# Reordering the seven fast-multiply products of the gate projection, with their accumulation, sum staging and sign steps

A Trainium2 kernel in raw Bass, reviewed for correctness before it was run.

## The reference

~~~python
import numpy as np
import jax
import jax.numpy as jnp
def _softmax(x, axis=-1):
    return jax.nn.softmax(x, axis=axis)
def _gelu(x):
    return jax.nn.gelu(x, approximate=True)
def _silu(x):
    return jax.nn.silu(x)
def _sigmoid(x):
    return jax.nn.sigmoid(x)
def _layernorm(x, axis=-1, eps=1e-05):
    m = jnp.mean(x, axis=axis, keepdims=True)
    v = jnp.var(x, axis=axis, keepdims=True)
    return (x - m) / jnp.sqrt(v + eps)
def _scatter_add(tgt, idx, src, axis=0):
    return tgt.at[idx].add(src)
def _segment_sum(src, seg, n):
    return jax.ops.segment_sum(src, seg, n)
kernel_name = 'mk_prb_d1_jaxref_r4_38bd3c'
def setup_inputs(seed: int=0):
    np.random.seed(seed)
    _w = jnp.asarray
    def _L0_attn_setup():
        import jax, jax.numpy as jnp
        import numpy as np
        K_FACTOR = 0.5
        key = jax.random.key(seed)
        k1, k2, k3, k4 = jax.random.split(key, 4)
        B, S, H, I = (1, 512, 1024, 2752)
        x = jax.random.normal(k1, (B, S, H), dtype=jnp.float32)
        w_gate = jax.random.normal(k2, (I, H), dtype=jnp.float32) * 0.02
        w_up = jax.random.normal(k3, (I, H), dtype=jnp.float32) * 0.02
        w_down = jax.random.normal(k4, (H, I), dtype=jnp.float32) * 0.02
        return {'x': x, 'w_gate': w_gate, 'w_up': w_up, 'w_down': w_down}
    _L0_attn_in = _L0_attn_setup()
    def _L0_ffn_setup():
        import jax, jax.numpy as jnp
        import numpy as np
        HID, INT, LAT, NE, K = (1024, 2048, 512, 8, 2)
        LN_EPS = 1e-05
        def _layernorm(x, gamma, beta):
            mu = jnp.mean(x, axis=-1, keepdims=True)
            var = jnp.var(x, axis=-1, keepdims=True)
            return (x - mu) * jax.lax.rsqrt(var + LN_EPS) * gamma + beta
        key = jax.random.key(seed)
        ks = jax.random.split(key, 8)
        s = lambda d: 1.0 / np.sqrt(d)
        return {'hidden_states': jax.random.normal(ks[0], (4, 512, HID), jnp.float32), 'gate_w': jax.random.normal(ks[1], (HID, NE), jnp.float32) * s(HID), 'up_w': jax.random.normal(ks[2], (HID, INT), jnp.float32) * s(HID), 'down_w': jax.random.normal(ks[3], (INT, HID), jnp.float32) * s(INT), 'fc1_w': jax.random.normal(ks[4], (HID, LAT), jnp.float32) * s(HID), 'fc2_w': jax.random.normal(ks[5], (LAT, HID), jnp.float32) * s(LAT), 'expert_w': jax.random.normal(ks[6], (LAT, LAT), jnp.float32), 'ln_gamma': jnp.ones((HID,), jnp.float32), 'ln_beta': jnp.zeros((HID,), jnp.float32)}
    _L0_ffn_in = _L0_ffn_setup()
    _d = {'L0_attn_x': _L0_attn_in['x'], 'L0_attn_w_gate': _L0_attn_in['w_gate'], 'L0_attn_w_up': _L0_attn_in['w_up'], 'L0_attn_w_down': _L0_attn_in['w_down'], 'L0_ffn_gate_w': _L0_ffn_in['gate_w'], 'L0_ffn_up_w': _L0_ffn_in['up_w'], 'L0_ffn_down_w': _L0_ffn_in['down_w'], 'L0_ffn_fc1_w': _L0_ffn_in['fc1_w'], 'L0_ffn_fc2_w': _L0_ffn_in['fc2_w'], 'L0_ffn_expert_w': _L0_ffn_in['expert_w'], 'L0_ffn_ln_gamma': _L0_ffn_in['ln_gamma'], 'L0_ffn_ln_beta': _L0_ffn_in['ln_beta']}
    _x0 = _d['L0_attn_x']
    _d['L0_attn_x'] = jax.random.normal(jax.random.fold_in(jax.random.key(seed), 1), (4, 512, 1024), dtype=_x0.dtype)
    del _x0
    return _d
def reference(L0_attn_x, L0_attn_w_gate, L0_attn_w_up, L0_attn_w_down, L0_ffn_gate_w, L0_ffn_up_w, L0_ffn_down_w, L0_ffn_fc1_w, L0_ffn_fc2_w, L0_ffn_expert_w, L0_ffn_ln_gamma, L0_ffn_ln_beta):
    def _L0_attn_ref(x, w_gate, w_up, w_down):
        import jax, jax.numpy as jnp
        import numpy as np
        K_FACTOR = 0.5
        s = jax.nn.silu(jnp.einsum('bsh,ih->bsi', x, w_gate))
        B, S, I = s.shape
        k = int(K_FACTOR * I)
        _, idx = jax.lax.top_k(-jnp.abs(s), k)
        flat = s.reshape(B * S, I)
        rows = jnp.arange(B * S)[:, None]
        flat = flat.at[rows, idx.reshape(B * S, k)].set(0.0)
        s = flat.reshape(B, S, I)
        s = s * jnp.einsum('bsh,ih->bsi', x, w_up)
        return jnp.einsum('bsi,hi->bsh', s, w_down)
    def _L0_ffn_ref(hidden_states, gate_w, up_w, down_w, fc1_w, fc2_w, expert_w, ln_gamma, ln_beta):
        import jax, jax.numpy as jnp
        import numpy as np
        HID, INT, LAT, NE, K = (1024, 2048, 512, 8, 2)
        LN_EPS = 1e-05
        def _layernorm(x, gamma, beta):
            mu = jnp.mean(x, axis=-1, keepdims=True)
            var = jnp.var(x, axis=-1, keepdims=True)
            return (x - mu) * jax.lax.rsqrt(var + LN_EPS) * gamma + beta
        logits = jnp.einsum('bsh,he->bse', hidden_states, gate_w)
        routing_weights, selected_experts = jax.lax.top_k(logits, K)
        h = jax.nn.relu(jnp.einsum('bsh,hi->bsi', hidden_states, up_w)) ** 2
        shared_out = jnp.einsum('bsi,ih->bsh', h, down_w)
        x_latent = jnp.einsum('bsh,hl->bsl', hidden_states, fc1_w)
        expert_out = jnp.einsum('bsl,lm->bsm', x_latent, expert_w)
        moe_out = expert_out * jnp.sum(routing_weights, axis=-1, keepdims=True)
        routed_out = jnp.einsum('bsl,lh->bsh', moe_out, fc2_w)
        return _layernorm(shared_out + routed_out, ln_gamma, ln_beta)
    x = L0_attn_x
    xn = _layernorm(x, axis=-1)
    x = x + _L0_attn_ref(xn, L0_attn_w_gate, L0_attn_w_up, L0_attn_w_down) + _L0_ffn_ref(xn, L0_ffn_gate_w, L0_ffn_up_w, L0_ffn_down_w, L0_ffn_fc1_w, L0_ffn_fc2_w, L0_ffn_expert_w, L0_ffn_ln_gamma, L0_ffn_ln_beta)
    return x
_drawn_inputs = setup_inputs
def setup_inputs(seed=0):
    import zlib
    import numpy as np
    out = dict(_drawn_inputs(seed))
    spreads = {'L0_ffn_ln_gamma': (1.0, 0.2), 'L0_ffn_ln_beta': (0.0, 0.1)}
    factors = {}
    for name, (base, spread) in spreads.items():
        noise = np.random.default_rng([zlib.crc32(name.encode()), seed]).standard_normal(out[name].shape)
        drawn = base * np.exp(spread * noise) if base else spread * noise
        out[name] = jnp.asarray(drawn.astype(out[name].dtype))
    for name, factor in factors.items():
        out[name] = (out[name] * factor).astype(out[name].dtype)
    return out
~~~

## The kernel before

This version passed the check below.

Parts that the change does not touch are left out, as marked.

~~~python
from collections import namedtuple
from contextlib import ExitStack
import numpy as np
import concourse.bass as bass
from concourse import mybir
F32 = mybir.dt.float32
F32R = mybir.dt.float32r
I32 = mybir.dt.int32
U8 = mybir.dt.uint8
BF16 = mybir.dt.bfloat16
I16 = mybir.dt.int16
ALU = mybir.AluOpType
ACT = mybir.ActivationFunctionType
AX = mybir.AxisListType
P = 128
N = 512
TOKENS, HID = 2048, 1024
GATED, SHARED, LATENT, EXPERTS = 2752, 2048, 512, 8
KEPT = GATED - GATED // 2
EPS = 1e-5
TILES = N // P
BLOCKS = TOKENS // N
HK = HID // P
HALF = HK // 2
LK = LATENT // P
GK = -(-GATED // P)
LAST = GATED - (GK - 1) * P
PAD = P - LAST
assert PAD == LAST
GC = -(-GATED // N)
TAIL = GATED - (GC - 1) * N
SC = SHARED // N
RING = 6
EXTRA = 4
RAW = 4
LAG = 4
BITS = 31
FAST = 2
PRODUCTS = ["A11 B11", "S2 T2", "A12 B21", "S3 T3", "S1 T1", "A22 T4", "S4 B22"]
PRODUCT_BANK = [[0, 2, 4, 6, 0, 2, 4], [6, 0, 2, 0, 2, 4, 6]]
FAST_LAG = 6
VECTOR_LO = "S1 T1"
Granule = namedtuple("Granule", "step k key tiles opens closes source")
_rest = [(("gate", c), HK) for c in range(2 * FAST, GC)]
_rest += [(("latent", 0), HK), (("hidden", 0), HK), (("hidden", 1), HK),
          (("routed", 0), LK), (("routed", 1), LK), (("shared", 0), HK), (("shared", 1), HK),
          (("hidden", 2), HK), (("hidden", 3), HK), (("up", GC - 2), HK), (("shared", 2), HK), (("shared", 3), HK)]
_rest += [(("up", c), HK) for c in range(GC - 2)]
_rest += [(("out", 0), GK), (("out", 1), GK)]
SET = {("gate", c): c % 2 for c in range(2 * FAST)}
SET.update({name: s % 2 for s, (name, n) in enumerate(_rest)})
GROUPS = [GC - 2, GC - 1, *range(GC - 2)]
CHUNKS = [c for g in GROUPS for c in range(4 * g, min(4 * g + 4, GK))]
def _first_pair(p):
    found = []
    for n in range(4 * HALF):
        c, k = 2 * p + n % 4 // 2, n // 4 + n % 2 * HALF
        found.append(Granule(("pair", p), n, ("gate", c), range(TILES), k == 0, n // 4 == HALF - 1 and n % 2 == 1,
                             (("gate", c), k)))
    return found
def _fast_pair(p):
    found = []
    for q, product in enumerate(PRODUCTS):
        right = product.split()[1]
        for k in range(HALF):
            if right[0] == "T":
                source = ("mixed", p, k, int(right[1]) - 1)
            else:
                source = (("gate", 2 * p + int(right[2]) - 1), k + HALF * (int(right[1]) - 1))
            found.append(Granule(("fast", p), HALF * q + k, ("fast", p, q), range(2), k == 0, k == HALF - 1, source))
    return found
class Plan:
    def __init__(self, later):
        self.later = later
        found = [g for p in range(FAST) for g in (_fast_pair(p) if later else _first_pair(p))]
        for name, n in _rest:
            found += [Granule(name, k, name, range(TILES), k == 0, k == n - 1, (name, k)) for k in range(n)]
# ... lines 78 to 86 left out
        self.read_at = {end[key] + LAG: key for key in end if key[0] in ("gate", "latent", "routed", "shared")}
        self.read_up_at = {end[("up", g)] + (2 if g == GROUPS[-1] else LAG): ("up", g) for g in range(GC - 1)}
        self.search_at = {end[("gate", GC - 1)] + LAG + 1 + 3 * k: k for k in range(BITS)}
        self.search_from, self.search_end = min(self.search_at), max(self.search_at) + 3
        self.mask_at = {max(self.search_end + 1 + i, end[("up", g)] + LAG + 1 if g < GC - 1 else 0): g
                        for i, g in enumerate(GROUPS[:-1])}
        self.mask_at[out0 + 3] = GROUPS[-1]
        self.gated_at = {out0 - TURN_LEAD + c: c for c in range(GK)}
        self.turned_at = {out0 - TURN_LEAD + 3 + c: c for c in range(AHEAD)}
        self.turned_at.update({out0 + c: c for c in range(AHEAD, GK)})
        assert len(self.mask_at) == GC
        self.read_hidden_at = {end[("hidden", i)] + LAG: ("hidden", i) for i in range(SC)}
        self.hidden_at = {end[("hidden", i)] + LAG + 1 + 2 * t: (i, t) for i in range(SC) for t in range(TILES)}
# ... lines 100 to 104 left out
        if later:
            self.fast_at = {end[("fast", p, q)] + FAST_LAG: (p, q) for p in range(FAST) for q in range(len(PRODUCTS))}
            self.signs_at = {end[("fast", p, q)] + FAST_LAG + 3: (p, q) for p in range(FAST) for q in (5, 6)}
TURN_AFTER = [5, 9, 13, 17]
AHEAD = 4
TURN_LEAD = 5
PLANS = [Plan(b > 0) for b in range(BLOCKS)]
FIRST_PLAN = PLANS[0]
STREAM = [(b, m) for b in range(BLOCKS) for m in range(PLANS[b].count)]
AT = {bm: g for g, bm in enumerate(STREAM)}
FIRST = [("token", 0), ("token", 1), ("weights", 0), ("token", 2), ("token", 3), ("weights", 1)]
# ... lines 116 to 119 left out
FIRST_FILLS = _m
FIRST_USES = [2, 2, 2, 2, 2, 2, 2, 2]
# ... lines 122 to 136 left out
def tokens_after(b, m):
    k = m - PLANS[b].out1
    return TURN_AFTER.index(k) if k in TURN_AFTER and b + 1 < BLOCKS else None
FILLED, USE, USED = {}, {}, []
_uses, _used = list(FIRST_USES), 0
# ... lines 142 to 166 left out
HIGH_FROM = {"latent": 0, "hidden": LK, "turn": LK + SC * TILES, "token": LK + SC * TILES + GK}
HIGHS = LK + SC * TILES + GK + 2 * TILES
def highs(b, kind, n):
    return 2 * TILES + b * HIGHS + HIGH_FROM[kind] + n
NV = TILES // 2
NS = TILES - NV
VECTOR_TILES, SCALAR_TILES = range(NV), range(NV, TILES)
SQUARE_LAG = 2
GPSIMD_HI = list(range(FIRST_PLAN.search_from, FIRST_PLAN.out0))
def scalar_his(m):
    return sum(1 for x in range(m + 1) if x not in GPSIMD_HI)
SLOT, BEFORE, LOADS = [], [], []
_last, _loads, _next = {}, [0] * (RING + EXTRA), 0
for _g, (_b, _m) in enumerate(STREAM):
    _fast = PLANS[_b].granules[_m].step[0] == "fast"
    if _fast and _m == 0:
        _order = [(_next + i) % RING for i in range(RING)] + list(range(RING, RING + EXTRA))
        _last.update({_s: _g - 1 for _s in range(RING, RING + EXTRA)})
# ... lines 185 to 194 left out
    LOADS.append(_loads[_s])
SOURCE_AT = {_g.source: _m for _m, _g in enumerate(FIRST_PLAN.granules)}
LOADED_AGAIN = {_g.source for _g in PLANS[-1].granules}
STORES, RAW_SLOT, RAW_BEFORE, RAW_LOADS = [], [], [], []
_stores, _last, _raws = [0] * RING, {}, [0] * (2 * RAW)
for _m, _g in enumerate(FIRST_PLAN.granules):
    _stores[SLOT[_m]] += _g.source in LOADED_AGAIN
    STORES.append(_stores[SLOT[_m]])
    _s = _m % (2 * RAW) if _g.step[0] == "pair" else _m % RAW
    RAW_SLOT.append(_s)
    RAW_BEFORE.append(_last.get(_s))
    _last[_s] = _m
    _raws[_s] += 1
    RAW_LOADS.append(_raws[_s])
MIXES = FAST * HALF
MIXED, POOL_LO, VECTOR_LOS = [], [], []
_pool, _vector = 0, 0
for _b, _m in STREAM:
    _g = PLANS[_b].granules[_m]
    if _g.source[0] == "mixed":
        if PRODUCTS[_g.key[2]] == VECTOR_LO:
            _vector += 1
        else:
            _pool += 1
    MIXED.append(_pool + _vector)
    POOL_LO.append(_pool)
    VECTOR_LOS.append(_vector)
SUM_ORDER = [(1, 0), (1, 1), (2, 0), (2, 1), (3, 0), (3, 1), (4, 0), (4, 1)]
SUMS_HI_AT = {8: 3, 10: 4}
SUMS_LO_AT = {8: 3, 16: 4}
def sum_count(b, i, j):
    return len(SUM_ORDER) * (b - 1) + SUM_ORDER.index((i, j)) + 1
MAG_STEPS = (GC - 1) + 4
def searched(k):
    return 1 + k * (2 + NV)
SEARCHES = searched(BITS) + TILES + 4
def program(nc, x, w_gate, w_up, w_down, up_w, down_w, fc1_w, expert_w, fc2_w, gamma, beta, routed_w, y):
    ctx = ExitStack()
    with ctx:
        def sb(name, shape, dt):
            return ctx.enter_context(nc.sbuf_tensor(name, shape, dt))
        def over(name, shape, dt, offset):
            return nc.alloc_sbuf_tensor_at(name, shape, dt, offset=offset)
        def sem(name):
            return ctx.enter_context(nc.semaphore(name))
        split_w = nc.dram_tensor("split_w", (FIRST_PLAN.count, P, 2, N), F32, kind="Internal").ap()
        mixed_w = nc.dram_tensor("mixed_w", (MIXES, 4, P, N), F32, kind="Internal").ap()
        size = GK * TILES * P * 4
        acc_at = -(-nc.sbuf_base // 32) * 32
        a_at = acc_at + TILES * HID * 4
        u_at = a_at + size
        rows_at = u_at + size
        raw_at = rows_at + 2 * HID * 4
        signs_at = raw_at + RAW * N * 4
        sb("regions", [P, (signs_at + GK * TILES * P - acc_at) // 4], F32)
        acc = over("acc", [P, TILES, HID], F32, acc_at)
        rows = over("rows", [P, 2, HID], F32, rows_at)
# ... lines 252 to 300 left out
        banks = [ctx.enter_context(nc.psum_tensor(f"bank{i}", [P, N], F32)) for i in range(8)]
# ... lines 302 to 312 left out
        sums_lo = sem("sums_lo")
        fast_silu = sem("fast_silu")
        rows_loaded = [sem(f"rows_loaded{i}") for i in range(2)]
        consts_loaded = sem("consts_loaded")
# ... lines 317 to 324 left out
        silu_done = sem("silu_done")
        signs_done = sem("signs_done")
        mag_ready = sem("mag_ready")
        route_ready = sem("route_ready")
# ... lines 329 to 482 left out
        def _(pool):
# ... lines 484 to 504 left out
            for b in range(BLOCKS):
                plan = PLANS[b]
                for m in range(plan.count):
                    g = AT[b, m]
                    if b == 0:
                        width = width_of(plan.granules[m])
                        words, hi, lo = raw_of(m)[:, 0:width], slot_of(g)[:, 0, 0:width], slot_of(g)[:, 1, 0:width]
                        if m in GPSIMD_HI:
                            raw_here(pool, m)
                            slot_free(pool, g)
                            pool.tensor_scalar(hi, words, 1.0, 1.0, ALU.mult, ALU.mult).then_inc(gpsimd_hi, 1)
                            pool.wait_ge(gpsimd_hi, GPSIMD_HI.index(m) + 1)
                        else:
                            pool.wait_ge(hi_ready, scalar_his(m))
                        pool.tensor_tensor(lo, words, hi, ALU.subtract).then_inc(lo_ready, 1)
                    elif POOL_LO[g] > POOL_LO[g - 1]:
                        pool.wait_ge(mixed_hi, MIXED[g])
                        pool.tensor_tensor(slot_of(g)[:, 1, :], slot_of(g)[:, 1, :].bitcast(F32), slot_of(g)[:, 0, :],
                                           ALU.subtract).then_inc(pool_lo, 1)
                    if b and m in SUMS_LO_AT:
                        for j in range(2):
                            sum_lo(b, SUMS_LO_AT[m], j)
                    if m - SQUARE_LAG in plan.hidden_at:
                        i, t = plan.hidden_at[m - SQUARE_LAG]
# ... lines 529 to 532 left out
                    if m in plan.gated_at:
                        c = CHUNKS[plan.gated_at[m]]
                        pool.wait_ge(masked, (b * GC + GROUPS.index(c // 4) + 1) * TILES)
                        if c == GK - 1:
                            pool.tensor_tensor(prod[:, c, :, LAST:P], prod[:, c, :, 0:LAST], mag[:, c, :, 0:LAST],
# ... lines 538 to 547 left out
        def _(act):
# ... lines 549 to 562 left out
            def turn_tokens(t, fills, b):
                for h in range(2):
                    bank = banks[2 * (t % 2) + h][:, :].rearrange("p (k n) -> p k n", n=P)
                    act.wait_ge(bank_filled, fills[h])
                    if b and t < 2:
                        act.activation((a11, a12)[h][t][:, :, :], bank, ACT.Copy).then_inc(copied, 1)
                    if b and t >= 2 and h == 1:
                        if t == 3:
                            act.wait_ge(summed, 8 * (b - 1) + 1)
                        act.activation(a22[:, :, :], bank, ACT.Copy).then_inc(copied, 1)
                    act.activation(tok[0][:, h * HALF:(h + 1) * HALF, t * P:(t + 1) * P], bank,
                                   ACT.Copy).then_inc(operand_hi, 1)
            def sum_hi(b, i, j):
                columns = slice(j * P, (j + 1) * P)
                act.wait_ge(summed, 8 * (b - 1) + 4 * j + i)
                if i > 2:
                    act.wait_ge(bank_filled, filled(b - 1, ("out", 1, TILES - 1)))
                whole = sums_raw[i][:, :, columns] if i < 3 else {3: a11, 4: a12}[i][j][:, :, :]
                act.activation(sums[i][0][:, :, columns], whole, ACT.Copy).then_inc(sums_hi, 1)
            def read_fast(b, p, q):
                c, d = 2 * p, 2 * p + 1
                for j in range(2):
                    key = ("fast", p, q, j)
                    bank, value = emptied(b, key)
                    if q == 0:
                        act.wait_ge(bank_filled, filled(b, key))
                        act.activation(mag[:, 4 * c:4 * c + 4, j, :],
                                       banks[bank][:, :].rearrange("p (k n) -> p k n", n=P),
                                       ACT.Copy).then_inc(bank_emptied[bank], 1)
                    if q in (2, 4, 5, 6):
                        chunk, t = {2: (c, j), 4: (d, 2 + j), 5: (c, 2 + j), 6: (d, j)}[q]
                        words = mag[:, 4 * chunk:4 * chunk + 4, t, :]
                        act.wait_ge(bank_emptied[bank], value)
                        act.activation(words, words, ACT.Silu).then_inc(fast_silu, 1)
            def read_step(b, name):
                kind, i = name
                if kind == "routed" and i == 0:
                    act.wait_ge(stored, 16 * (b * 2 * TILES + 1))
                    act.wait_ge(route_ready, (b + 1) * (TILES + 1))
                for t in range(TILES):
                    bank = bank_of((*name, t))
                    if kind == "gate":
                        act.wait_ge(bank_filled, filled(b, (*name, t)))
                        if i < GC - 1:
                            act.activation(mag[:, 4 * i:4 * i + 4, t, :],
                                           banks[bank][:, :].rearrange("p (k n) -> p k n", n=P),
                                           ACT.Silu).then_inc(bank_emptied[bank], 1)
                        else:
                            act.activation(mag[:, GK - 2, t, :], banks[bank][:, 0:P], ACT.Silu).then_inc(silu_done, 1)
                            act.activation(mag[:, GK - 1, t, 0:LAST], banks[bank][:, P:P + LAST],
                                           ACT.Silu).then_inc(silu_done, 1)
                    if kind == "latent":
                        act.wait_ge(bank_filled, filled(b, (*name, t)))
                        act.activation(latent[0][:, t, :], banks[bank][:, :], ACT.Copy).then_inc(operand_hi, 1)
                    if kind == "hidden":
                        if b == 0 and i == 0 and t == 0:
                            for n in range(2):
                                act.wait_ge(mixes_stored[n], 16 * (MIXES // 2))
# ... lines 621 to 651 left out
            for b in range(BLOCKS):
                plan = PLANS[b]
                for m in range(plan.count):
                    g = AT[b, m]
                    if b == 0 and m not in GPSIMD_HI:
                        split(m)
                    if plan.granules[m].source[0] == "mixed":
                        act.wait_ge(slot_loaded[SLOT[g]], 16 * LOADS[g])
                        act.activation(slot_of(g)[:, 0, :], slot_of(g)[:, 1, :].bitcast(F32),
                                       ACT.Copy).then_inc(mixed_hi, 1)
                    if b and m in SUMS_HI_AT:
                        for j in range(2):
                            sum_hi(b, SUMS_HI_AT[m], j)
                    if b and m in plan.fast_at:
                        read_fast(b, *plan.fast_at[m])
                    for at in (plan.read_at, plan.read_hidden_at):
# ... lines 668 to 674 left out
                    for t in range(TILES):
                        if m == plan.norm_at[t]:
                            standard(TILES + 8 * b + t, t)
                        if m == plan.tokens_at[t] and b + 1 < BLOCKS:
                            standard(TILES + 8 * b + TILES + t, t)
                    if m in plan.turn_tokens_at and b + 1 < BLOCKS:
                        t = plan.turn_tokens_at[m]
                        turn_tokens(t, [filled(b, ("token", t, h)) for h in range(2)], b + 1)
# ... lines 683 to 692 left out
        def _(pe):
# ... lines 694 to 748 left out
            def granule_product(b, m):
# ... lines 750 to 763 left out
                for t in range(TILES):
# ... lines 765 to 773 left out
                    else:
                        left = {"routed": latent, "shared": hidden, "out": prod_t}[kind]
                        c = CHUNKS[k] if kind == "out" else k
                        if kind == "out" and c == GK - 1:
                            assert not granule.opens and not granule.closes
                            pe.matmul(out[:, :], left[0][:, c, s], right[0], start=False, stop=False)
                            last = pe.matmul(out[:, :], left[0][:, c, s], right[1], start=False, stop=False)
# ... lines 781 to 789 left out
            for kind, i in FIRST:
# ... lines 791 to 796 left out
                else:
                    for k in range(LK):
                        pe.wait_ge(first_lo, 2 * LK + k + 1 if i else 2 * k + 2)
                        for t in range(LK):
                            if k == 0 and i:
                                pe.wait_ge(bank_emptied[4 + t], 2)
                            last = product(banks[4 + t][:, :], [p[:, k, t * P:(t + 1) * P] for p in expert],
# ... lines 804 to 829 left out
        def _(dve):
            def moments(e, t, src):
# ... lines 832 to 836 left out
                dve.wait_ge(norm_step, 5 * e + 4)
                dve.tensor_scalar(var[:, t:t + 1], mv[:, t, 1:2], EPS, None, ALU.add).then_inc(norm_step, 1)
            def inverse(e, t):
                dve.wait_ge(std_ready, e + 1)
# ... lines 841 to 848 left out
            def turn_tokens(t, highs, b):
                if b and t >= 2:
                    sum_tokens(t - 2, highs, b)
                for h in range(2):
                    bank = 2 * (t % 2) + h
                    s = slice(t * P, (t + 1) * P)
                    dve.wait_ge(operand_hi, highs + h + 1)
                    if b and t < 2:
                        dve.wait_ge(copied, 6 * (b - 1) + 2 * t + h + 1)
                    dve.tensor_tensor(tok[1][:, h * HALF:(h + 1) * HALF, s],
                                      banks[bank][:, :].rearrange("p (k n) -> p k n", n=P),
                                      tok[0][:, h * HALF:(h + 1) * HALF, s], ALU.subtract).then_inc(bank_emptied[bank], 1)
            def sum_tokens(j, highs, b):
# ... lines 862 to 868 left out
                dve.wait_ge(copied, 6 * (b - 1) + 4 + j + 1)
                dve.tensor_tensor(s1, a21, a22[:, :, :], ALU.add).then_inc(summed, 1)
                dve.wait_ge(summed, at + 1)
                dve.tensor_tensor(s2, s1, a11[j][:, :, :], ALU.subtract).then_inc(summed, 1)
                dve.wait_ge(summed, at + 2)
                dve.tensor_tensor(a11[j][:, :, :], a11[j][:, :, :], a21, ALU.subtract).then_inc(summed, 1)
                dve.tensor_tensor(a12[j][:, :, :], a12[j][:, :, :], s2, ALU.subtract).then_inc(summed, 1)
            def mix(n):
                b11, b21, b12, b22 = (raw_of(4 * n + i)[:, :] for i in range(4))
                t1, t2, t3, t4 = (mixes[n % 2][:, i, :] for i in range(4))
                for i in range(4):
                    raw_here(dve, 4 * n + i)
                if n >= 2:
                    dve.wait_ge(mixes_stored[n % 2], 16 * (n // 2))
                dve.tensor_tensor(t1, b12, b11, ALU.subtract).then_inc(mixes_made, 1)
                dve.tensor_tensor(t3, b22, b12, ALU.subtract).then_inc(mixes_made, 1)
                dve.wait_ge(mixes_made, 4 * n + 1)
                dve.tensor_tensor(t2, b22, t1, ALU.subtract).then_inc(mixes_made, 1)
                dve.wait_ge(mixes_made, 4 * n + 3)
                dve.tensor_tensor(t4, b21, t2, ALU.subtract).then_inc(mixes_made, 1)
            def read_fast(b, p, q):
                c, d = 2 * p, 2 * p + 1
                for j in range(2):
                    key = ("fast", p, q, j)
                    bank, value = emptied(b, key)
                    words = banks[bank][:, :].rearrange("p (k n) -> p k n", n=P)
                    c11, c21 = mag[:, 4 * c:4 * c + 4, j, :], mag[:, 4 * c:4 * c + 4, 2 + j, :]
                    c12, c22 = mag[:, 4 * d:4 * d + 4, j, :], mag[:, 4 * d:4 * d + 4, 2 + j, :]
                    out, term, made_by = {1: (c12, c11, 0), 2: (c11, c11, 1), 3: (c21, c12, 1), 4: (c12, c12, 3),
                                          5: (c21, c21, 4), 6: (c12, c12, 4)}[q]
                    dve.wait_ge(bank_filled, filled(b, key))
                    other, other_value = emptied(b, ("fast", p, made_by, j))
                    dve.wait_ge(bank_emptied[other], other_value)
                    if q == 4:
                        dve.tensor_tensor(c22, words, c21, ALU.add)
                    dve.tensor_tensor(out, words, term, ALU.add).then_inc(bank_emptied[bank], 1)
            def read_gate(b, c):
                if c < GC - 1:
                    if b and c < 2 * FAST:
                        p = c // 2
                        dve.wait_ge(fast_silu, (b - 1) * 8 * FAST + 8 * p + (8 if c % 2 else 6))
                        dve.wait_ge(sums_lo, sum_count(b, *SUM_ORDER[-1]))
                    else:
                        for t in range(TILES):
                            bank, value = emptied(b, ("gate", c, t))
                            dve.wait_ge(bank_emptied[bank], value)
                    parts = [(slice(4 * c, 4 * c + 4), slice(0, P))]
                else:
                    dve.wait_ge(silu_done, (b + 1) * 2 * TILES)
                    parts = [(GK - 2, slice(0, P)), (GK - 1, slice(0, LAST))]
                for i, (ks, ns) in enumerate(parts):
                    dve.tensor_scalar(positive[:, ks, :, ns], mag[:, ks, :, ns], 0.0, 2.0, ALU.is_ge,
                                      ALU.mult).then_inc(signs_done, 1)
                    dve.wait_ge(signs_done, b * (GC + 1) + c + i + 1)
                    bits = mag[:, ks, :, ns].bitcast(I32)
                    dve.tensor_scalar(bits, bits, 0x7FFFFFFF, None, ALU.bitwise_and).then_inc(mag_ready, 1)
            def read_logits(b):
                for t in range(TILES):
                    bank = bank_of(("gate", GC - 1, t))
                    dve.max(top[:, t, :], banks[bank][:, TAIL:TAIL + EXPERTS]).then_inc(route_ready, 1)
                dve.wait_ge(route_ready, b * (TILES + 1) + TILES)
                dve.tensor_tensor(route[:, :], top[:, :, 0], top[:, :, 1], ALU.add).then_inc(route_ready, 1)
            def read_step(b, name):
                kind, i = name
                if kind == "gate":
                    read_gate(b, i)
                    if i == GC - 1:
                        read_logits(b)
                        dve.memset(mag[:, GK - 1, :, LAST:P], -1.0).then_inc(mag_ready, 1)
                        dve.memset(prod[:, GK - 1, :, LAST:P], 0.0).then_inc(mag_ready, 1)
                        for t in range(TILES):
                            bank = bank_of(("gate", GC - 1, t))
                            for ks, ns, first in ((GK - 2, slice(0, P), TAIL + EXPERTS),
                                                  (GK - 1, slice(0, LAST), TAIL + EXPERTS + P)):
                                ins = dve.scalar_tensor_tensor(
                                    out=prod[:, ks, t, ns], in0=positive[:, ks, t, ns], scalar=-1.0,
                                    in1=banks[bank][:, first:first + ns.stop], op0=ALU.add, op1=ALU.mult)
                                ins.then_inc(bank_emptied[bank] if ks == GK - 1 else kept, 1)
                for t in range(TILES):
                    key = (*name, t)
                    bank, value = emptied(b, key)
# ... lines 950 to 954 left out
                    if kind == "shared":
# ... lines 956 to 958 left out
                        dve.tensor_tensor(acc[:, t, cols], banks[bank][:, :], acc[:, t, cols],
                                          ALU.add).then_inc(bank_emptied[bank], 1)
                    if kind == "up":
                        dve.wait_ge(bank_filled, filled(b, key))
                        dve.scalar_tensor_tensor(out=prod[:, 4 * i:4 * i + 4, t, :],
                                                 in0=positive[:, 4 * i:4 * i + 4, t, :], scalar=-1.0,
                                                 in1=banks[bank][:, :].rearrange("p (k n) -> p k n", n=P),
                                                 op0=ALU.add, op1=ALU.mult).then_inc(bank_emptied[bank], 1)
            def settle(b, k):
                at = b * SEARCHES + searched(k) + NV
# ... lines 969 to 977 left out
            def search_bit(b, k):
                at = b * SEARCHES + searched(k)
                for i, t in enumerate(VECTOR_TILES):
                    dve.wait_ge(search, at + i)
                    dve.tensor_scalar(junk_v[:, :, :], mag[:, :, t, :], cand[:, t:t + 1], float(1 - (GATED - KEPT)),
                                      ALU.is_lt, ALU.add, accum_out=cnt[:, t:t + 1]).then_inc(search, 1)
            def drop_ties(b):
                at = b * SEARCHES + searched(BITS)
                for t in range(TILES):
                    dve.wait_ge(search, at + t)
                    dve.tensor_scalar(junk_v[:, :, :], mag[:, :, t, :], thr[:, t:t + 1], None, ALU.is_ge, ALU.add,
                                      accum_out=cnt[:, t:t + 1]).then_inc(search, 1)
                dve.wait_ge(search, at + TILES)
                dve.tensor_scalar(extra[:, :], cnt[:, :], -float(KEPT), None, ALU.add).then_inc(search, 1)
                dve.wait_ge(search, at + TILES + 1)
                dve.tensor_reduce(most[:, 0:1], extra[:, :], AX.X, ALU.max).then_inc(search, 1)
# ... lines 994 to 999 left out
                with dve.If(excess > 0):
                    dve.scalar_tensor_tensor(out=cand[:, :], in0=thr[:, :], scalar=0.7 * 2.0 ** -23, in1=thr[:, :],
                                             op0=ALU.mult, op1=ALU.add)
                    for t in range(TILES):
                        dve.drain()
                        dve.tensor_scalar(junk_v[:, :, :], mag[:, :, t, :], cand[:, t:t + 1], None, ALU.is_ge,
                                          ALU.add, accum_out=cnt[:, t:t + 1])
                    dve.drain()
                    dve.tensor_scalar(taken[:, :], cnt[:, :], float(KEPT), None, ALU.is_ge)
                    dve.tensor_scalar(neg[:, :], cnt[:, :], -float(KEPT), None, ALU.add)
                    dve.drain()
                    dve.copy_predicated(thr[:, :], taken[:, :], cand[:, :])
# ... lines 1012 to 1016 left out
                    for t in range(TILES):
                        dve.drain()
                        dve.tensor_scalar(junk_s[:, :, :], mag[:, :, t, :], thr[:, t:t + 1], None, ALU.is_equal)
                        dve.drain()
                        dve.tensor_tensor_scan(rank, equal, equal, 0.0, ALU.add, ALU.max)
                        dve.drain()
                        dve.scalar_tensor_tensor(out=equal, in0=rank, scalar=extra[:, t:t + 1], in1=equal,
                                                 op0=ALU.is_le, op1=ALU.mult)
                        dve.drain()
                        dve.scalar_tensor_tensor(out=mag[:, :, t, :], in0=junk_s[:, :, :], scalar=neg[:, t:t + 1],
                                                 in1=mag[:, :, t, :], op0=ALU.mult, op1=ALU.add)
                    dve.drain()
            def mask(b, g):
                ks = slice(4 * g, min(4 * g + 4, GK))
                for t in range(TILES):
                    bank, value = emptied(b, ("up", g, t) if g < GC - 1 else ("gate", g, t))
                    dve.wait_ge(bank_emptied[bank], value)
                    if g == GC - 1:
                        dve.wait_ge(kept, (b + 1) * TILES)
                    dve.scalar_tensor_tensor(out=prod[:, ks, t, :], in0=mag[:, ks, t, :], scalar=thr[:, t:t + 1],
                                             in1=prod[:, ks, t, :], op0=ALU.is_ge, op1=ALU.mult)\
                       .then_inc(masked, 1)
            def add_out(b, i):
                for t in range(TILES):
# ... lines 1041 to 1043 left out
                    dve.tensor_tensor(acc[:, t, i * N:(i + 1) * N], banks[bank][:, :], acc[:, t, i * N:(i + 1) * N],
                                      ALU.add).then_inc(bank_emptied[bank], 1)
            def apply_norm(b, t):
                at = (b * TILES + t) * 4
# ... lines 1048 to 1051 left out
            def apply_rest(b, t):
                at = (b * TILES + t) * 4
                dve.wait_ge(apply_step, at + 2)
                dve.tensor_tensor(acc[:, t, :], acc[:, t, :], beta_all[:, :], ALU.add).then_inc(apply_step, 1)
                dve.wait_ge(apply_step, at + 3)
                dve.wait_ge(rows_loaded[t % 2], 16 * (2 + 4 * b + t // 2 + 1))
                dve.tensor_tensor(acc[:, t, :], acc[:, t, :], rows_of(t), ALU.add).then_inc(apply_step, 1)
            def first_copy(h):
                for t in range(LK):
# ... lines 1061 to 1064 left out
            dve.memset(most[:, :], 0.0).then_inc(constants_set, 1)
            dve.wait_ge(constants_set, 1)
            normalise(0, 0, 1)
            normalise(1, 1, 1)
            turn_tokens(0, 0, 0)
            turn_tokens(1, 2, 0)
            normalise(2, 2, 2)
            normalise(3, 3, 2)
            first_copy(0)
            turn_tokens(2, 4, 0)
            turn_tokens(3, 6, 0)
            first_copy(1)
            dve.wait_ge(consts_loaded, 32)
            for b in range(BLOCKS):
                plan = PLANS[b]
                for m in range(plan.count):
                    g = AT[b, m]
                    if b == 0 and m % 4 == 0 and m // 4 < MIXES:
                        mix(m // 4)
                    if VECTOR_LOS[g] > (VECTOR_LOS[g - 1] if g else 0):
                        dve.wait_ge(mixed_hi, MIXED[g])
                        dve.tensor_tensor(slot_of(g)[:, 1, :], slot_of(g)[:, 1, :].bitcast(F32), slot_of(g)[:, 0, :],
                                          ALU.subtract).then_inc(vector_lo, 1)
                    if b and m in plan.fast_at and plan.fast_at[m][1]:
                        read_fast(b, *plan.fast_at[m])
                    if b and m in plan.signs_at:
                        p, q = plan.signs_at[m]
                        read_gate(b, 2 * p + q - 5)
                    if m in plan.read_at:
                        read_step(b, plan.read_at[m])
                    if m - SQUARE_LAG - 1 in plan.hidden_at:
                        i, t = plan.hidden_at[m - SQUARE_LAG - 1]
                        n = i % 2 * TILES + t
                        dve.wait_ge(squared, b * SC * TILES + i * TILES + t + 1)
                        dve.tensor_tensor(hidden[1][:, n, :], squares[:, n, :], hidden[0][:, n, :],
                                          ALU.subtract).then_inc(hidden_lo, 1)
                    if m in plan.read_up_at:
                        read_step(b, plan.read_up_at[m])
                    if m == plan.search_from:
                        dve.wait_ge(mag_ready, (b + 1) * MAG_STEPS)
                        dve.memset(cand[:, :].bitcast(I32), 1 << (BITS - 1)).then_inc(search, 1)
                    if m in plan.search_at:
                        if plan.search_at[m]:
                            settle(b, plan.search_at[m] - 1)
                        search_bit(b, plan.search_at[m])
                    if m == plan.search_end:
                        settle(b, BITS - 1)
                        drop_ties(b)
                    if m in plan.mask_at:
                        mask(b, plan.mask_at[m])
                    for t in range(TILES):
                        if m == plan.norm_at[t]:
                            for i in (2, 3):
                                bank, value = emptied(b, ("shared", i, t))
                                dve.wait_ge(bank_emptied[bank], value)
# ... lines 1120 to 1123 left out
                        if m == plan.norm_at[t] + 2:
                            apply_rest(b, t)
                        if m == plan.tokens_at[t] and b + 1 < BLOCKS:
                            normalise(TILES + 8 * b + TILES + t, t, 2 + 4 * b + 2 + t // 2 + 1)
                    if m in plan.turn_tokens_at and b + 1 < BLOCKS:
                        t = plan.turn_tokens_at[m]
                        turn_tokens(t, highs(b, "token", 2 * t), b + 1)
# ... lines 1131 to 1140 left out
def kernel(**inputs):
# ... lines 1142 to 1155 left out
    args = [nc.dram_tensor(f"{k}_dram", v.shape, F32, kind="ExternalInput").ap() for k, v in arrays.items()]
    y = nc.dram_tensor("y_dram", (TOKENS, HID), F32, kind="ExternalOutput").ap()
    routed_w = nc.dram_tensor("routed_w", (LATENT, HID), F32, kind="Internal").ap()
# ... lines 1159 to 1162 left out
~~~

## The change

From the second token block on, the gate projection uses a Winograd-form 2x2 multiply with seven products. The change moves the S1 and S4 products ahead of S3 and A22 T4, so the sum S3 is needed later and the second column chunk finishes before the first. The accumulation table, the Silu targets, the sign extraction order and the hi/lo staging of S3 and S4 follow the new order. The vector engine's share of the residual work moves to the A22 T4 product.

~~~diff
--- before.py
+++ after.py
@@ -35,12 +35,12 @@
 RAW = 4
 LAG = 4
 BITS = 31
 FAST = 2
-PRODUCTS = ["A11 B11", "S2 T2", "A12 B21", "S3 T3", "S1 T1", "A22 T4", "S4 B22"]
+PRODUCTS = ["A11 B11", "S2 T2", "A12 B21", "S1 T1", "S4 B22", "S3 T3", "A22 T4"]
 PRODUCT_BANK = [[0, 2, 4, 6, 0, 2, 4], [6, 0, 2, 0, 2, 4, 6]]
 FAST_LAG = 6
-VECTOR_LO = "S1 T1"
+VECTOR_LO = "A22 T4"
 Granule = namedtuple("Granule", "step k key tiles opens closes source")
 _rest = [(("gate", c), HK) for c in range(2 * FAST, GC)]
 _rest += [(("latent", 0), HK), (("hidden", 0), HK), (("hidden", 1), HK),
           (("routed", 0), LK), (("routed", 1), LK), (("shared", 0), HK), (("shared", 1), HK),
@@ -218,11 +218,11 @@
             _pool += 1
     MIXED.append(_pool + _vector)
     POOL_LO.append(_pool)
     VECTOR_LOS.append(_vector)
-SUM_ORDER = [(1, 0), (1, 1), (2, 0), (2, 1), (3, 0), (3, 1), (4, 0), (4, 1)]
-SUMS_HI_AT = {8: 3, 10: 4}
-SUMS_LO_AT = {8: 3, 16: 4}
+SUM_ORDER = [(1, 0), (1, 1), (2, 0), (2, 1), (4, 0), (4, 1), (3, 0), (3, 1)]
+SUMS_HI_AT = {8: 4, 10: 3}
+SUMS_LO_AT = {8: 4, 16: 3}
 def sum_count(b, i, j):
     return len(SUM_ORDER) * (b - 1) + SUM_ORDER.index((i, j)) + 1
 MAG_STEPS = (GC - 1) + 4
 def searched(k):
@@ -589,9 +589,9 @@
                         act.activation(mag[:, 4 * c:4 * c + 4, j, :],
                                        banks[bank][:, :].rearrange("p (k n) -> p k n", n=P),
                                        ACT.Copy).then_inc(bank_emptied[bank], 1)
                     if q in (2, 4, 5, 6):
-                        chunk, t = {2: (c, j), 4: (d, 2 + j), 5: (c, 2 + j), 6: (d, j)}[q]
+                        chunk, t = {2: (c, j), 4: (d, j), 5: (d, 2 + j), 6: (c, 2 + j)}[q]
                         words = mag[:, 4 * chunk:4 * chunk + 4, t, :]
                         act.wait_ge(bank_emptied[bank], value)
                         act.activation(words, words, ACT.Silu).then_inc(fast_silu, 1)
             def read_step(b, name):
@@ -893,21 +893,21 @@
                     bank, value = emptied(b, key)
                     words = banks[bank][:, :].rearrange("p (k n) -> p k n", n=P)
                     c11, c21 = mag[:, 4 * c:4 * c + 4, j, :], mag[:, 4 * c:4 * c + 4, 2 + j, :]
                     c12, c22 = mag[:, 4 * d:4 * d + 4, j, :], mag[:, 4 * d:4 * d + 4, 2 + j, :]
-                    out, term, made_by = {1: (c12, c11, 0), 2: (c11, c11, 1), 3: (c21, c12, 1), 4: (c12, c12, 3),
-                                          5: (c21, c21, 4), 6: (c12, c12, 4)}[q]
+                    out, term, made_by = {1: (c21, c11, 0), 2: (c11, c11, 1), 3: (c22, c21, 1), 4: (c12, c22, 3),
+                                          5: (c21, c21, 3), 6: (c21, c21, 5)}[q]
                     dve.wait_ge(bank_filled, filled(b, key))
                     other, other_value = emptied(b, ("fast", p, made_by, j))
                     dve.wait_ge(bank_emptied[other], other_value)
-                    if q == 4:
-                        dve.tensor_tensor(c22, words, c21, ALU.add)
+                    if q == 5:
+                        dve.tensor_tensor(c22, words, c22, ALU.add)
                     dve.tensor_tensor(out, words, term, ALU.add).then_inc(bank_emptied[bank], 1)
             def read_gate(b, c):
                 if c < GC - 1:
                     if b and c < 2 * FAST:
                         p = c // 2
-                        dve.wait_ge(fast_silu, (b - 1) * 8 * FAST + 8 * p + (8 if c % 2 else 6))
+                        dve.wait_ge(fast_silu, (b - 1) * 8 * FAST + 8 * p + (6 if c % 2 else 8))
                         dve.wait_ge(sums_lo, sum_count(b, *SUM_ORDER[-1]))
                     else:
                         for t in range(TILES):
                             bank, value = emptied(b, ("gate", c, t))
@@ -918,9 +918,9 @@
                     parts = [(GK - 2, slice(0, P)), (GK - 1, slice(0, LAST))]
                 for i, (ks, ns) in enumerate(parts):
                     dve.tensor_scalar(positive[:, ks, :, ns], mag[:, ks, :, ns], 0.0, 2.0, ALU.is_ge,
                                       ALU.mult).then_inc(signs_done, 1)
-                    dve.wait_ge(signs_done, b * (GC + 1) + c + i + 1)
+                    dve.wait_ge(signs_done, b * (GC + 1) + (c ^ 1 if b and c < 2 * FAST else c) + i + 1)
                     bits = mag[:, ks, :, ns].bitcast(I32)
                     dve.tensor_scalar(bits, bits, 0x7FFFFFFF, None, ALU.bitwise_and).then_inc(mag_ready, 1)
             def read_logits(b):
                 for t in range(TILES):
@@ -1088,9 +1088,9 @@
                     if b and m in plan.fast_at and plan.fast_at[m][1]:
                         read_fast(b, *plan.fast_at[m])
                     if b and m in plan.signs_at:
                         p, q = plan.signs_at[m]
-                        read_gate(b, 2 * p + q - 5)
+                        read_gate(b, 2 * p + 6 - q)
                     if m in plan.read_at:
                         read_step(b, plan.read_at[m])
                     if m - SQUARE_LAG - 1 in plan.hidden_at:
                         i, t = plan.hidden_at[m - SQUARE_LAG - 1]
~~~

## The check

The check is the build for the chip, then a run in the instruction-level simulator with its race detector on. The run must end, and the outputs must be finite and agree with the reference within bounds. The ways it can end:

A. it passes
B. a data race: two accesses to the same memory (SBUF, PSUM or DRAM) that nothing orders, a PSUM bank conflict among them
C. a semaphore race: a wait that different increments can meet, or an increment or clear that is not ordered with a wait and can change what the wait sees
D. deadlock or hang: instructions wait on each other for ever, whether the build finds the cycle, the simulator stops, or the run times out
E. NaN or inf turns up in an output or on the way
F. wrong values: finite, but they differ from the reference by more than the check allows
G. a read of memory that was never written or still holds another tile's data, or an access out of bounds
H. the build refuses the kernel: no space, an operand or instruction that the hardware rules do not allow, or a check of the builder such as low-precision accumulation
I. the chip stops the program with an error

## The review, before the run

**Algebra.** `mix` gives T4 = B21 − T2, so C21 = U3 + A22·T4. The new table runs as follows.
- q0: c11 = P1.
- q1: c21 = P1 + S2T2 = U2.
- q2: c11 becomes C11.
- q3: c22 = U2 + S1T1 = U4.
- q4: c12 = U4 + S4B22 = C12.
- q5: c22 = U4 + S3T3 = C22, then c21 = U2 + S3T3 = U3.
- q6: c21 = U3 + A22T4 = C21.

All four quadrants are right. Only the rounding order of C22 changes.

**Read-after-write on `mag`.** The Trainium skill ("VectorE: DVE Perf Modes") says same-engine program order does not protect a read after a write, so each `made_by` matters.
- q3 waits on q1 (c21), q4 on q3 (c22), and q6 on q5, whose increment sits on the c21 write.
- q5 waits on q3, which covers c22 and, through q3's own wait, c21.

**Least trusted place.** q5 overwrites c22, which q4 reads as its term, yet `5: (c21, c21, 3)` does not wait for q4. The old table always named the last toucher, and `read_gate` waits on `signs_done` for just such an overwrite.
- Pair-relative, q4 is read at m = 19 + 6 = 25 and q5 at m = 29.
- At m = 25 ACT waits for q4's `bank_emptied` for both j before its Silu. Only after that, at m = 26, does it issue the copy that increments `mixed_hi`.
- The new `VECTOR_LO` product covers granules 24–27, so DVE at m = 26 executes `dve.wait_ge(mixed_hi, MIXED[g])`.
- That chain orders q4's read before q5's write, for both pairs.

**Silu.** The targets (c,j), (d,j), (d,2+j), (c,2+j) for q = 2, 4, 5, 6 are exactly the quadrants finished there. No raw value is read after its Silu. The q5 c22 write carries no increment, but the following c21 write does, which is the pattern the old q4 used.

**Signs.** Chunk d is complete after six Silus and chunk c after eight, which matches `6 if c % 2 else 8`. `2 * p + 6 - q` gives d at q5 and c at q6. The sign order is now 1, 0, 3, 2, 4, 5, 5. `c ^ 1` yields waits of 1, 2, 3, 4 above a base of 7b, then 5, 6, 7, so each wait names its own increment.

**Sums.** ACT makes S4 hi at m = 8 and S3 hi at m = 10. Pool makes the lo parts at m = 8 and m = 16. Both agree with the new `SUM_ORDER`. S4 is needed at granule 16 and S3 at 20. Both still wait for the previous block's last output product. `positive` still waits for all eight lo sums through `SUM_ORDER[-1]`.

**Banks.** `PRODUCT_BANK` is unchanged and keyed by q. Each use still has one increment, placed after the last read, including q5's two reads.

**Deadlock.**
- At m = 25 DVE does lo(25), which needs ACT's mixed copy 25; ACT issues that before its Silu wait. DVE then reads q4, which needs PE through granule 19 only.
- lo(26) follows ACT's Silu. PE needs it only at granule 26. With ten slots, granule 26 needs PE past 16.
- In the second pair, granule 40 waits for the q1 read at m = 41, and nothing before that depends on granule 40.

**Mixed counts.** ACT increments in granule order and `MIXED` counts both engines. Pool keeps 12 granules per pair and DVE 4.

**Aliasing.** c21 is now written earlier (m = 13). c11 writes the same chunks at m = 9, and both follow `bank_filled`, hence the previous output phase. A hidden buffer overlapping only tiles 2–3 is unlikely. The c12/c22 chunks are first touched later than before.

**Hidden code.** The PE operand choice and its lo waits are not shown. They appear to derive from `PRODUCTS`, `sum_count` and the counters, so they should follow the new order.

Chances: A 88%, B 4%, C 1%, D 2%, E 0.5%, F 3%, G 0.5%, H 0.5%, I 0.5%.

Forecast: A

## The result

The version passed the check. It also gave the right result on a Trainium2 chip.

## An earlier try

An earlier version of this change deadlocked:

~~~text
DeadlockException: Deadlock detected!
simulate(): machine quiescent with 54 timeline(s) still parked — deadlock:
  core 0 I-19679: parked on SemWait { wait: SyncWait { sync_type: semaphore, id: 154, ant_name: Some("signs_done"), wait_mode: sem_ge_imm, wait_value: Some(9), wait_reg: None }, receive_overhead_ns: 7 }
  core 0 I-19681: parked on DeviceAcquire { device: Engine { engine: DVE, component: WAIT_STAGE }, role: OTHER, parts: DeviceParts { mask: 65535, mode: 0 } }
  core 0 I-3478: parked on SemWait { wait: SyncWait { sync_type: semaphore, id: 127, ant_name: Some("mixed_hi"), wait_mode: sem_ge_imm, wait_value: Some(19), wait_reg: None }, receive_overhead_ns: 35 }
  core 0 I-3480: parked on DeviceAcquire { device: Engine { engine: Pool, component: WAIT_STAGE }, role: OTHER, parts: DeviceParts { mask: 65535, mode: 0 } }
  core 0 I-3482: parked on DeviceAcquire { device: Engine { engine: Pool, component: WAIT_STAGE }, role: OTHER, parts: DeviceParts { mask: 65535, mode: 0 } }
  core 0 I-3484: parked on DeviceAcquire { device: Engine { engine: Pool, component: WAIT_STAGE }, role: OTHER, parts: DeviceParts { mask: 65535, mode: 0 } }
[cut]
~~~

From that version to this one:

~~~diff
--- before.py
+++ after.py
@@ -913,19 +913,19 @@
                             bank, value = emptied(b, ("gate", c, t))
                             dve.wait_ge(bank_emptied[bank], value)
                     parts = [(slice(4 * c, 4 * c + 4), slice(0, P))]
                 else:
                     dve.wait_ge(silu_done, (b + 1) * 2 * TILES)
                     parts = [(GK - 2, slice(0, P)), (GK - 1, slice(0, LAST))]
                 for i, (ks, ns) in enumerate(parts):
                     dve.tensor_scalar(positive[:, ks, :, ns], mag[:, ks, :, ns], 0.0, 2.0, ALU.is_ge,
                                       ALU.mult).then_inc(signs_done, 1)
-                    dve.wait_ge(signs_done, b * (GC + 1) + c + i + 1)
+                    dve.wait_ge(signs_done, b * (GC + 1) + (c ^ 1 if b and c < 2 * FAST else c) + i + 1)
                     bits = mag[:, ks, :, ns].bitcast(I32)
                     dve.tensor_scalar(bits, bits, 0x7FFFFFFF, None, ALU.bitwise_and).then_inc(mag_ready, 1)
             def read_logits(b):
                 for t in range(TILES):
                     bank = bank_of(("gate", GC - 1, t))
                     dve.max(top[:, t, :], banks[bank][:, TAIL:TAIL + EXPERTS]).then_inc(route_ready, 1)
                 dve.wait_ge(route_ready, b * (TILES + 1) + TILES)
                 dve.tensor_tensor(route[:, :], top[:, :, 0], top[:, :, 1], ALU.add).then_inc(route_ready, 1)
             def read_step(b, name):
~~~

## Which parts matter

Each of these was run through the same check:

- the change without its part at lines 39 to 42 (from `PRODUCTS = ["A11 B11", "S2 T2", "A12 B21", "S3 T3", "S1 T1", "A22 T4",`) of the kernel before: gave wrong values ("output 0 (4, 512, 1024): relative error 2.359e-01 (under 2e-2 is asked for); farthest at (3, 367, 603): -0.2713451385498047 for 3.298429250717163")
- the change without its part at lines 909 to 909 (from `dve.wait_ge(fast_silu, (b - 1) * 8 * FAST + 8 * p + (8 if c % 2 else 6`) of the kernel before: deadlocked ("DeadlockException: Deadlock detected! / simulate(): machine quiescent with 53 timeline(s) still parked — deadlock: /   core 0 I-19676: parked on SemWait { wait: SyncWait { sync_type: semaphore, id: 134, ant_name: Some("fast_silu"), wait_mode: sem_ge_imm, wait_value: Some(8), wait_reg: None }, receive_overhead_ns: 11 }")
- the change without its part at lines 922 to 1092 (from `dve.wait_ge(signs_done, b * (GC + 1) + c + i + 1)`) of the kernel before: deadlocked ("DeadlockException: Deadlock detected! / simulate(): machine quiescent with 53 timeline(s) still parked — deadlock: /   core 0 I-19676: parked on SemWait { wait: SyncWait { sync_type: semaphore, id: 134, ant_name: Some("fast_silu"), wait_mode: sem_ge_imm, wait_value: Some(8), wait_reg: None }, receive_overhead_ns: 11 }")

## Why

Counts below take `end[key]` as a step's last granule index. The line that sets it is left out, but the printed wait values agree with it.

**Sign count.** GC is 6, so each block raises `signs_done` 7 times and block 1 starts at 7.
- `read_gate(b, 2 * p + 6 - q)` gives the chunk order 1, 0, 3, 2.
- `(c ^ 1 if b and c < 2 * FAST else c)` then waits for 8, 9, 10, 11. Chunks 4 and 5 wait for 12, 13, 14. Each wait names the increment just above it.
- The earlier try kept `b * (GC + 1) + c + i + 1`. DVE reaches chunk 1 first (m = 32), raises the count to 8 and waits for 9. The ninth increment belongs to chunk 0 (m = 36), later in the same DVE stream, so DVE waits for itself. The tool shows `signs_done` with `wait_value: Some(9)`.
- The Pool wait on `mixed_hi` 19 is downstream. It names granule 34. ACT has made copies 17 and 18 at m = 32 and 33, and then needs the q6 `bank_emptied` that parked DVE never gives.

**Silu count.** Chunk d (c12, c22) is finished by the Silus of q4 and q5. With the two of q2 that makes six, and q6 brings eight. The line `(6 if c % 2 else 8)` says so.
- Without it, DVE at m = 32 asks for 8 on chunk 1. Silus seven and eight come from ACT at m = 33, after DVE's own q6 read at m = 33, which lies behind the parked wait. The run shows `fast_silu`, `Some(8)`.
- Without lines 922 to 1092, chunk 0 is asked for at m = 32, and the kept line also gives 8. The lock is the same and comes before the `signs_done` wait, so of the failing runs only the earlier try shows what the old `signs_done` formula does.

**Products against the table.** The new `out, term, made_by` table gives c12 = U4 + S4 B22, c22 = U4 + S3 T3 and c21 = U3 + A22 T4. With the old `PRODUCTS`, c22 at q3 becomes U2 + S3 T3. From there c12 ends as C22, c22 as C21, and c21 as no wanted quadrant. That run gave finite wrong values, with relative error 2.359e-01.

**Read-after-write on `mag`.** q3, q4 and q6 wait for q1, q3 and q5, the writers of their terms. q5 waits for q3, which wrote c22 and had itself waited for q1, the writer of c21. In q5 the c22 write has no increment, but the later c21 write does, and ACT's Silus wait for that one.

**Write-after-read on c22.** q4 reads it and q5 overwrites it under `5: (c21, c21, 3)`. A chain exists: ACT waits for q4's emptying at m = 25 and then raises `mixed_hi` at m = 26. DVE waits for that through `dve.wait_ge(mixed_hi, MIXED[g])` before q5 at m = 29.

**Not settled.** No run removes the Silu map, the `made_by` table, the `SUM_ORDER` group or `VECTOR_LO` alone. A Silu map left old would turn U4 into Silu(U4) in c22 at q4, ahead of q5's add (not run). The PE waits and the buffers that alias `mag` lie in left-out lines.

## On a chip

This version gave the right result on a Trainium2 chip, so values and termination there are shown. The Trainium skill ("VectorE: DVE Perf Modes") reports stale same-engine reads where no semaphore stands between two consecutive DVE instructions. The code puts a `bank_emptied` wait before each such read in `read_fast`, but nothing shown says whether the c22 overwrite would be safe on a chip without the `mixed_hi` chain.

## The review in hindsight

The forecast was right. The deciding steps were the two counts worked with numbers: "`c ^ 1` yields waits of 1, 2, 3, 4 above a base of 7b" and six Silus for chunk d against eight for chunk c. The earlier try and two of the left-out runs deadlock at exactly these counts, with the printed values 9, 8 and 8.

The algebra step was also load-bearing. It ties each position q to one product, and the run with the old `PRODUCTS` failed by value.

The place named as least trusted, c22 between q4 and q5, did not turn out to be where variants broke. The review found a true ordering chain, but did not show that the check depends on it. The run without lines 39 to 42 also kept the old `VECTOR_LO`. That puts DVE's `mixed_hi` waits at local granules 16 to 19, so the chain at m = 26 is gone. It still got as far as comparing outputs, and no race is printed. This hints that the detector does not report that overwrite here, though left-out lines might order it some other way.

The sign counts deserved more of the weight than the three sentences they got. The alias remark, "unlikely", rested on plausibility, but the layout lines are left out.

## What to carry to other kernels

When steps of one engine are reordered, recompute every wait whose value comes from an index such as a chunk number. If the index no longer equals the position in program order, the engine can wait for an increment it issues later itself.

Treat the order of producers, the thresholds of their readers and the accumulation table as one unit. Here, leaving out the product order gave wrong values, and leaving out either of two reader parts gave a deadlock.

When a variant deadlocks, read the wait value and count which instruction would raise it. A second parked engine may only be downstream.
